# A change to a kernel

A Trainium2 kernel in raw Bass. Each change is traced through the code before it is run; then its result is given, and at the end why.

## The inputs

The reference program's inputs, by name, type and shape:

~~~text
x: float32 [16, 64, 256]
ctx_1024: float32 [16, 1601, 256]
L0_xattn_Wq: float32 [256, 256]
L0_xattn_bq: float32 [256]
L0_xattn_Wkv: float32 [256, 512]
L0_xattn_bkv: float32 [512]
L0_xattn_Wout: float32 [256, 256]
L0_xattn_bout: float32 [256]
L0_attn_w_qkv: float32 [256, 768]
L0_attn_w_out: float32 [256, 256]
L0_attn_b_out: float32 [256]
L0_ffn_gate_w: float32 [8, 256]
L0_ffn_w_gate: float32 [8, 256, 352]
L0_ffn_w_up: float32 [8, 256, 352]
L0_ffn_w_down: float32 [8, 352, 256]
L0_ffn_sw_gate: float32 [256, 704]
L0_ffn_sw_up: float32 [256, 704]
L0_ffn_sw_down: float32 [704, 256]
L1_xattn_W: float32 [256, 512]
L1_xattn_b: float32 [256]
L1_attn_mask: bool [4, 512]
L1_attn_W_qk: float32 [256, 1024]
L1_attn_W_v: float32 [256, 256]
L1_attn_W_out: float32 [256, 256]
L1_attn_b_out: float32 [256]
L1_attn_conv: float32 [8, 21]
L1_ffn_W1: float32 [8, 1024, 256]
L1_ffn_b1: float32 [8, 1024]
L1_ffn_W2: float32 [8, 256, 1024]
L1_ffn_b2: float32 [8, 256]
~~~

## The kernel

This version passes the check below. Parts that the changes do not touch are left out, as marked.

~~~python
import concourse.bass as bass
from concourse import mybir
from contextlib import ExitStack
f32 = mybir.dt.float32
f32r = mybir.dt.float32r
ALU = mybir.AluOpType
ACT = mybir.ActivationFunctionType
AX = mybir.AxisListType
P = 128
D = 256
CH = D // P
B, S = 16, 64
T = B * S // P
NK = 1601
NKP = NK + 1
KT = -(-NK // P)
KLAST = NK - P * (KT - 1)
# ... lines 18 to 44 left out
    V = lambda b, lo, hi: [("V", b, 0, u) for u in range(lo, hi)] if b < B else []
# ... lines 46 to 75 left out
def xattn_buffers(nc, ctx):
    sb = lambda n, s, d=f32: ctx.enter_context(nc.sbuf_tensor("xa_" + n, s, d))
    E = {
        "raw": sb("raw", [P, CH, NKP]),
        "KS": sb("keys", [KROWS, 8, NKP], f32r),
        "V": [sb(f"values{j}", [P, KT, VROW]) for j in range(2)],
# ... lines 82 to 85 left out
    for n in ("x_in", "consts_in", "wv_in", "wk_in", "raw_in", "raw_half", "w_in", "init", "rows_in"):
        E[n] = ctx.enter_context(nc.semaphore("xa_" + n))
# ... lines 88 to 104 left out
def xattn(nc, X, stats, lnT, consts, c, E, ln, w, csum, early_out, early_done):
    ctx = ExitStack()
    with ctx:
        sb = lambda n, s, d=f32: ctx.enter_context(nc.sbuf_tensor(n, s, d))
        sem = lambda n: ctx.enter_context(nc.semaphore(n))
        raw, KS, V, wo, bo = E["raw"], E["KS"], E["V"], E["wo"], E["bo"]
        wq, bq, bk, bvq = E["wq"], E["bq"], E["bk"], E["bv"]
        x_in, wk_in, wv_in, w_in, raw_in, init, rows_in = [E[n] for n in ("x_in", "wk_in", "wv_in", "w_in", "raw_in", "init", "rows_in")]
# ... lines 113 to 149 left out
        w_hi, wv_lo, bo_added = [sem("xa_" + n) for n in ("w_hi", "wv_lo", "bo_added")]
        hi_done, lo_done, csum_done = sem("xa_hi_done"), sem("xa_lo_done"), sem("xa_csum_done")
        full = {k: sem(f"xa_{k}_full") for k in RING}
        free = {k: sem(f"xa_{k}_free") for k in RING if k != "E"}
        khi, klo = sem("xa_khi"), sem("xa_klo")
        kst_in = [sem(f"xa_kst_in{h}") for h in range(2)]
        q_in = [sem(f"xa_q_in{j}") for j in range(2)]
        sc_full = {k: sem(f"xa_{k}_full") for k in SCORES}
        mx_done, nm_done, mt_full, mrow = sem("xa_mx_done"), sem("xa_nm_done"), sem("xa_mt_full"), sem("xa_mrow")
        ex_done, pv_done, o_ev = sem("xa_ex_done"), sem("xa_pv_done"), sem("xa_o_ev")
        rec_done, on_done = sem("xa_rec_done"), sem("xa_on_done")
        stats_done = sem("xa_stats")
        ew_in, e_stat, e_var, e_std, e_norm = [sem("xa_" + n) for n in ("ew_in", "e_stat", "e_var", "e_std", "e_norm")]
        ewh_done, ewl_done, elh_done, ell_done, e_mul, e_rot = [sem("xa_" + n) for n in ("ewh", "ewl", "elh", "ell", "e_mul", "e_rot")]
        qch = sem("xa_qch")
        order = xattn_order()
        ordinal, users = {}, {}
        for step in order:
            kind = step[0]
# ... lines 169 to 184 left out
        def _(sp):
# ... lines 186 to 238 left out
        def _(pool):
# ... lines 240 to 246 left out
            for step in order:
                k, b, h, u = step
                if step == ("mx", 0, 0, 0):
                    pool.wait_ge(w_in, 16 * 6)
                    pool.wait_ge(norm, T)
                    for t in range(T):
                        nc.gpsimd.tensor_tensor(X[:, t], X[:, t], bo[:], ALU.add).then_inc(bo_added, 1)
# ... lines 254 to 267 left out
                if k == "lh":
                    pool.wait_ge(elh_done, u + 1)
                    nc.gpsimd.tensor_tensor(el_lo[:, u], lnT[:, u, 0:wide], el_hi[:, u].bitcast(f32), ALU.subtract).then_inc(ell_done, 1)
                if k == "P":
# ... lines 272 to 279 left out
                    if turned:
                        pool.wait_ge(e_mul, nth(*step))
                        nc.gpsimd.tensor_tensor(dst, dst, erot, ALU.add).then_inc(e_rot, 1)
                if k == "E":
# ... lines 284 to 288 left out
                    nc.gpsimd.tensor_tensor(oN[:, :, (b % 2) * S:(b % 2 + 1) * S], o_sb[:],
                                            bvq[:].unsqueeze(2).to_broadcast([P, 4, S]), ALU.add).then_inc(on_done, 1)
        @block.scalar
        def _(act):
# ... lines 293 to 303 left out
            for g in (0, 2):
                act.wait_ge(tr, g + 1)
                nc.scalar.activation(lnT[:, 0, (g // 2) * 512:(g // 2) * 512 + 512], LNP[g], ACT.Copy).then_inc(ev_act, 1)
            act.wait_ge(w_in, 16 * 6)
            act.wait_ge(wv_lo, 1)
            for step in order:
# ... lines 310 to 321 left out
                elif k == "V":
                    nt = 2 if u < 6 else 1
                    rows = P if u < 6 else KLAST
# ... lines 325 to 346 left out
                elif k == "lh":
                    act.wait_ge(full["V"], nth("V", B - 1, 0, 6))
                    act.wait_ge(free["N"], EARLY_TILES)
                    nc.scalar.activation(el_hi[:, u], lnT[:, u, 0:wide], ACT.Copy).then_inc(elh_done, 1)
# ... lines 351 to 356 left out
                elif k == "st":
                    nt = 2 if u < 6 else 1
                    rows = P if u < 6 else KLAST
# ... lines 360 to 364 left out
        def _(dve):
            dve.wait_ge(x_in, 16)
            for t in range(T):
                nc.vector.bn_stats(stats[:, t], X[:, t]).then_inc(stat, 1)
            for t in range(T):
                dve.wait_ge(stat, t + 1)
                nc.vector.bn_aggr(mv[:, t], stats[:, t]).then_inc(stat, 1)
            dve.wait_ge(stat, 2 * T)
            nc.vector.tensor_scalar(var[:], mv[:, :, 1], 1e-5, None, ALU.add).then_inc(var_done, 1)
# ... lines 374 to 380 left out
            for g in (1, 3):
                dve.wait_ge(tr, g + 1)
                nc.vector.tensor_copy(lnT[:, 1, (g // 2) * 512:(g // 2) * 512 + 512], LNP[g]).then_inc(ev_dve, 1)
            dve.wait_ge(w_in, 16 * 6)
            for step in order:
                k, b, h, u = step
                if k == "cv":
# ... lines 388 to 397 left out
                    for ch in range(CH):
                        nc.vector.tensor_reduce(csum[:, ch, u, b:b + 1], raw[:, ch, lo:hi], AX.X, ALU.add).then_inc(csum_done, 1)
# ... lines 400 to 414 left out
                elif k == "mt":
                    dve.wait_ge(mt_full, nth(*step))
                    nc.vector.tensor_copy(QS[b % 2][96:KROWS, h::2, :],
                                          OP[h][96:KROWS, 0:P].unsqueeze(1).to_broadcast([KROWS - 96, 4, P])).then_inc(mrow, 1)
                elif k == "Q":
                    q0 = nth(*step)
                    dve.wait_ge(full["Q"], q0)
                    nc.vector.tensor_tensor(qtmp[:], PJ[bank(step)][:, 0:2 * P].rearrange("p (h n) -> p h n", h=2),
                                            bq[:].unsqueeze(2).to_broadcast([P, 2, P]), ALU.add).then_inc(qch, 1)
# ... lines 424 to 433 left out
                elif k == "W":
                    dve.wait_ge(full["W"], nth(*step))
                    dve.wait_ge(bo_added, T)
                    xs = X[:, b, u * P:(u + 1) * P]
                    nc.vector.tensor_tensor(xs, xs, PJ[bank(step)][:, 0:P], ALU.add).then_inc(free["W"], 1)
                    if u == 1:
                        dve.wait_ge(free["W"], nth(*step))
                        nc.vector.bn_stats(stats[:, b], X[:, b]).then_inc(stats_done, 1)
                elif step == ("as", 0, 0, 0):
                    dve.wait_ge(stats_done, EARLY_TILES)
                    for t in range(EARLY_TILES):
                        nc.vector.bn_aggr(emv[:, t], stats[:, t]).then_inc(e_stat, 1)
                    dve.wait_ge(e_stat, EARLY_TILES)
                    nc.vector.tensor_scalar(evar[:], emv[:, :, 1], 1e-5, None, ALU.add).then_inc(e_var, 1)
# ... lines 448 to 459 left out
        def _(pe):
# ... lines 461 to 476 left out
            def wait_bank(step):
# ... lines 478 to 480 left out
                kind = before[0]
                pe.wait_ge({"mx": mx_done, "st": ex_done, "E": rec_done}.get(kind) or free[kind], nth(*before))
            for step in order:
# ... lines 484 to 496 left out
                elif k == "V":
                    if (b, u) == (0, 0):
                        pe.wait_ge(wv_lo, 1)
                    for kk in range(2 if u < 6 else 1):
                        kt = 2 * u + kk
                        rows = P if kt < KT - 1 else KLAST
# ... lines 503 to 506 left out
                elif k == "Q":
                    if b == 0:
                        pe.wait_ge(w_in, 16 * 6)
# ... lines 510 to 552 left out
                elif k == "st":
# ... lines 554 to 556 left out
                    for kk in range(2 if u < 6 else 1):
                        kt = 2 * u + kk
                        rows = P if kt < KT - 1 else KLAST
# ... lines 560 to 563 left out
                elif k == "pv":
                    pe.wait_ge(ex_done, nth("st", b, h, u))
                    for kk in range(2 if u < 6 else 1):
                        kt = 2 * u + kk
                        rows = P if kt < KT - 1 else KLAST
# ... lines 569 to 576 left out
def stage_weights(nc, ctx, tag, sources, **shapes):
    W = {n: ctx.enter_context(nc.sbuf_tensor(f"{tag}_w_{n}", s, f32)) for n, s in shapes.items()}
    w_in = ctx.enter_context(nc.semaphore(f"{tag}_w_in"))
    return W, w_in, [(W[n][:], sources[n], w_in) for n in shapes]
LN_TILES = (T, T - EARLY_TILES, T, T, T, T)
LN_SEMS = ("stat", "var", "std", "norm", "tr", "ev_dve", "ev_act")
def layer_norm(nc, k, sems, X, stats, lnT, c, loads=(), also={}, y=None):
    ctx = ExitStack()
    with ctx:
        sb = lambda n, s, d=f32: ctx.enter_context(nc.sbuf_tensor(f"ln{k}_{n}", s, d))
# ... lines 587 to 598 left out
        def _(sp):
# ... lines 600 to 602 left out
        def _(dve):
            for t in tiles:
                nc.vector.bn_aggr(mv[:, t], stats[:, t]).then_inc(stat, 1)
            dve.wait_ge(stat, s0 + now)
            nc.vector.tensor_scalar(var[:, ready], mv[:, ready, 1], 1e-5, None, ALU.add).then_inc(var_done, 1)
# ... lines 608 to 612 left out
            for n, (q, ch) in enumerate(quads):
                if ch == 1:
                    dve.wait_ge(tr, t0 + n + 1)
                    nc.vector.tensor_copy(lnT[:, ch, q * 512:q * 512 + 512], PS[n][:]).then_inc(ev_dve, 1)
        @block.scalar
        def _(act):
# ... lines 619 to 622 left out
            for n, (q, ch) in enumerate(quads):
                if ch == 0:
                    act.wait_ge(tr, t0 + n + 1)
                    nc.scalar.activation(lnT[:, ch, q * 512:q * 512 + 512], PS[n][:], ACT.Copy).then_inc(ev_act, 1)
        @block.tensor
        def _(pe):
# ... lines 629 to 635 left out
        def _(pool):
# ... lines 637 to 641 left out
def add_bias(nc, pool, X, row, w_in, loaded, added):
    pool.wait_ge(w_in, loaded)
    for t in range(T):
        nc.gpsimd.tensor_tensor(X[:, t], X[:, t], row[:], ALU.add).then_inc(added, 1)
ATTENTION_SEMS = ("ln_hi", "ln_lo", "w_hi", "w_lo", "pj", "pj_free", "v_free", "rot", "ones0", "ones1", "bias_added", "km_pool", "km_act", "v_in",
                  "s_full", "t_full", "o_full", "ot_full", "y_full", "mx", "sub", "exp", "t_ev", "rcp", "norm", "ot_ev", "y_ev", "stats")
def self_attention(nc, tag, sems, X, stats, lnT, c, W, w_in, bias, heads, dk, dv, mask, rope=False, conv_bias=None, loads=(), early=None):
# ... lines 649 to 653 left out
    with ctx:
        sb = lambda n, s, d=f32: ctx.enter_context(nc.sbuf_tensor(f"{tag}_{n}", s, d))
        sem = lambda n: ctx.enter_context(nc.semaphore(f"{tag}_{n}"))
        names = ["q", "k"] + (["qr", "kr"] if rope else [])
        loaded = 16 * (len(names) + 3)
# ... lines 659 to 678 left out
        pj, pj_free, v_free, rot_done, bias_added, stats_done = [sems[n] for n in ("pj", "pj_free", "v_free", "rot", "bias_added", "stats")]
        ones = [sems[f"ones{e}"] for e in range(2)]
# ... lines 681 to 683 left out
        t_ev, rcp_done, norm_done, ot_ev, y_ev = [sems[n] for n in ("t_ev", "rcp", "norm", "ot_ev", "y_ev")]
        if conv_bias is not None:
# ... lines 686 to 688 left out
            ext_done, ext_out, cb_in, bias_done = [sem(n) for n in ("ext_done", "ext_out", "cb_in", "bias")]
            NPOS = conv.shape[1]
            E0 = S - 1 - NPOS // 2
        if early:
            early_from, early_done = early
            early_in = sem("early_in")
# ... lines 695 to 717 left out
        def zeros_and_ones(eng, e):
            rows_ = slice(e * S, (e + 1) * S)
            eng.memset(Vd[rows_, :, :, 1 - e, :], 0.0).then_inc(ones[e], 1)
            eng.memset(Vd[rows_, :, :, e, dv], 1.0).then_inc(ones[e], 1)
        @block.sync
        def _(sp):
            if conv_bias is not None:
# ... lines 725 to 727 left out
                sp.dma_start(scratch.rearrange("h (r l) -> h r l", l=L), ext[:].unsqueeze(1).to_broadcast([heads, S, L])).then_inc(ext_out, 16)
# ... lines 729 to 739 left out
        def _(pe):
            mm = nc.tensor.matmul
            pe.wait_ge(w_in, loaded)
# ... lines 743 to 822 left out
        def _(pool):
            zeros_and_ones(nc.gpsimd, 0)
            pool.wait_ge(ones[0], 2)
# ... lines 826 to 829 left out
            def place(t, j):
# ... lines 831 to 845 left out
        def _(dve):
            if conv_bias is not None:
                dve.wait_ge(cb_in, 16)
                nc.vector.tensor_copy(ext[:, 0:E0], ext[:, E0:E0 + 1].to_broadcast([heads, E0])).then_inc(ext_done, 1)
                nc.vector.tensor_copy(ext[:, E0 + NPOS:], ext[:, E0 + NPOS - 1:E0 + NPOS].to_broadcast([heads, E0])).then_inc(ext_done, 1)
            zeros_and_ones(nc.vector, 1)
            for e in range(2):
                dve.wait_ge(ones[e], 2)
            for n in range(0, T, 2):
# ... lines 855 to 858 left out
                if n // 2 < CH:
                    k = n // 2
                    dve.wait_ge(ln_hi, k + 1)
                    nc.vector.tensor_tensor(lnL[:, k], lnT[:, k, skipped:], lnH[:, k].bitcast(f32), ALU.subtract).then_inc(ln_lo, 1)
            turns = 0
            for m, (name, ch, g) in enumerate(order):
# ... lines 865 to 874 left out
                else:
# ... lines 876 to 878 left out
                    nc.vector.tensor_tensor(dst, dst, rot[:], ALU.add).then_inc(rot_done, 1)
# ... lines 880 to 882 left out
            def less_max(t):
# ... lines 884 to 886 left out
                if conv_bias is not None:
                    halves = lambda a: a[:].rearrange("p (e h) s -> p e (h s)", e=2)
                    nc.vector.scalar_tensor_tensor(halves(Sc), SC[:, :, 0:heads * S // 2], float(dk) ** -0.5, halves(CB),
                                                   ALU.mult, ALU.add).then_inc(bias_done, 1)
# ... lines 891 to 894 left out
                nc.vector.tensor_tensor(Sc[:], src, mxt[:].unsqueeze(2).to_broadcast([P, heads, S]), ALU.subtract).then_inc(sub_done, 1)
            def normalise(t):
# ... lines 897 to 901 left out
                nc.vector.tensor_tensor(oN[:], outs[:, :, 0:dv], rs[:].unsqueeze(2).to_broadcast([P, heads, dv]), ALU.mult).then_inc(norm_done, 1)
            def add(t):
                dve.wait_ge(bias_added, T)
                dve.wait_ge(y_full, t + 1)
                xs = X[:, t]
                nc.vector.tensor_tensor(xs, xs, WP[:, 0, 0:D], ALU.add).then_inc(y_ev, 1)
                dve.wait_ge(y_ev, t + 1)
                nc.vector.bn_stats(stats[:, t], xs).then_inc(stats_done, 1)
# ... lines 910 to 917 left out
        def _(act):
# ... lines 919 to 948 left out
            def values(n):
                act.wait_ge(pj, n + 1)
                if n == 1:
                    for e in range(2):
                        act.wait_ge(ones[e], 2)
# ... lines 954 to 956 left out
            for k in range(CH):
                nc.scalar.activation(lnH[:, k], lnT[:, k, skipped:], ACT.Copy).then_inc(ln_hi, 1)
                values(2 * k + 1)
            act.wait_ge(w_in, loaded)
# ... lines 961 to 972 left out
FE = 352
NE = 8
NX = NE + 2
TOPK = 2
ROUTED_SCALE = 2.5
# ... lines 978 to 998 stand in the diff
    dn = [[ctx.enter_context(nc.sbuf_tensor(f"moe_dn{j}{k}", [P, 3, D], f32r)) for k in range(2)] for j in range(2)]
    hi, lo = [ctx.enter_context(nc.semaphore(f"moe_w_{n}")) for n in ("hi", "lo")]
    parts = ((gu[0], gu_raw[0]), (dn[0], dn_raw[0]), (gu[1], gu_raw[1]), (dn[1], dn_raw[1]))
    def high(act):
        act.wait_ge(w_in, loaded)
# ... lines 1004 to 1012 left out
    return gu, dn, lo, low, {"act": high, "pool": first}
UNITS = [(f, g) for f in range(3) for g in range(2)]
NU, ND = len(UNITS), T // 2
def expert_order():
    shared = lambda s, lo, hi: [("su", s, n) for n in range(lo, hi)]
    down = lambda s: [("sd", s, n) for n in range(ND)]
    o = shared(0, 0, NU) + shared(1, 0, 1) + down(0) + shared(1, 1, NU)
    o += [("xt", 0, 0), ("xt", 1, 0), ("up", 0, 0)]
    for i in range(NT + 1):
# ... lines 1022 to 1035 stand in the diff
        m8, s8 = sb("m8", [P, T]), sb("s8", [P, T])
        comb = sb("comb", [P, T, NE])
        steps, tiles, first, last8 = sb("steps", [P, NE, NE]), sb("tiles", [P, NE]), sb("first", [P, NE]), sb("last8", [P, NE])
        pos, here = sb("pos", [P, T, NE]), sb("here", [P, T, NE])
        p2 = sb("p2", [P, 2, T])
        w2 = sb("w2", [P, 2, T])
# ... lines 1042 to 1051 stand in the diff
        back = [ex[:, n * D:(n + 1) * D] for n in range(2 * T)]
        GU = [ctx.enter_context(nc.psum_tensor(f"{tag}_GU{j}", [P, 2, 512], f32)) for j in range(2)]
        DN = [ctx.enter_context(nc.psum_tensor(f"{tag}_DN{j}", [P, 2, D], f32)) for j in range(2)]
        RT = ctx.enter_context(nc.psum_tensor(f"{tag}_RT", [P, 512], f32))
        HP = ctx.enter_context(nc.psum_tensor(f"{tag}_HP", [P, 4, P], f32))
        LG = RT[:, 0:T * NE].rearrange("p (t e) -> p t e", e=NE)
        PRE = RT[:, T * NE:(2 * T + 1) * NE].rearrange("p (t e) -> p t e", e=NE)
        XP = RT[:, 0:D].rearrange("p (k s) -> p k s", s=P)
        lnH, lnL = sb("lnH", [P, CH, T * P], f32r), sb("lnL", [P, CH, T * P], f32r)
        ln_hi, ln_lo = sem("ln_hi"), sem("ln_lo")
        lg_full, r, rexp, chosen, placed = sem("lg_full"), sem("r"), sem("rexp"), sem("chosen"), sem("placed")
# ... lines 1063 to 1069 stand in the diff
        order = expert_order()
        GROUPS = {"su": "GU", "up": "GU", "sd": "DN", "dn": "DN"}
        users = {g: [x for x in order if GROUPS.get(x[0]) == g] for g in ("GU", "DN")}
        def nth(*step):
# ... lines 1074 to 1080 left out
        block = ctx.enter_context(nc.Block())
        @block.sync
        def _(sp):
            sp.wait_ge(w_lo, 4)
# ... lines 1085 to 1099 stand in the diff
            pe.wait_ge(w_in, loaded)
            for t in range(T):
                for k in range(CH):
                    last = mm(LG[:, t, :], lnT[:, k, t * P:(t + 1) * P], gate[:, k, :], start=k == 0, stop=k == CH - 1)
# ... lines 1104 to 1109 left out
            def bank_free(step):
# ... lines 1111 to 1115 left out
                elif before and before[0] == "dn":
                    pe.wait_ge(y_ev, before[1] + 1)
# ... lines 1118 to 1125 left out
            for step in order:
                k, i, n = step
                if k == "xt":
                    pe.wait_ge(xs_in[i % NXS], 16 * (i // NXS + 1))
# ... lines 1130 to 1152 left out
                elif k == "xt":
# ... lines 1154 to 1156 left out
                    last.then_inc(xt_full, 1)
                elif k == "up":
                    if i == 0:
                        pe.wait_ge(placed, 2)
                        pe.wait_ge(w_in, loaded + 16 * len(last_experts))
# ... lines 1162 to 1183 left out
        def _(act):
# ... lines 1185 to 1192 left out
            for k in range(CH):
                nc.scalar.activation(lnH[:, k], lnT[:, k], ACT.Copy).then_inc(ln_hi, 1)
            act.wait_ge(r, 2)
            nc.scalar.activation(sc8[:], lg[:], ACT.Exp).then_inc(rexp, 1)
            for step in order:
# ... lines 1198 to 1210 left out
                elif k == "ht":
                    act.wait_ge(ht_full, i + 1)
                    if i >= 2:
                        act.wait_ge(dn_full, nth("dn", i - 2, 0))
                    nc.scalar.activation(HT[i % 2][:], HP[:, 0:3, :], ACT.Copy).then_inc(ht_ev, 1)
                elif k == "dn":
                    act.wait_ge(dn_full, nth(*step))
                    ge(act, y_out[i % NYS], 16 * (i // NYS))
                    nc.scalar.activation(YS[i % NYS][:], DN[(nth(*step) - 1) % 2][:, 0, :], ACT.Copy).then_inc(y_ev, 1)
        @block.gpsimd
        def _(pool):
# ... lines 1222 to 1227 left out
                s_ = slice(g * 512, (g + 1) * 512)
                nc.gpsimd.tensor_tensor(h[1][0:hi - lo, f, s_], h32[n % 2][0:hi - lo], h[0][0:hi - lo, f, s_].bitcast(f32),
                                        ALU.subtract).then_inc(hlo_done[0], 1)
            pool.wait_ge(placed, 1)
# ... lines 1232 to 1244 stand in the diff
            def step_(ins):
                n_[0] += 1
                ins.then_inc(r, 1)
                dve.wait_ge(r, n_[0])
            over8 = lambda a: a.unsqueeze(2).to_broadcast([P, T, NE])
# ... lines 1250 to 1255 stand in the diff
            def compared(tiles_):
                for t in tiles_:
                    ts = slice(t * NE, (t + 1) * NE)
                    mine = sc8[:, t].unsqueeze(2).to_broadcast([P, NE, NE])
                    other = sc8[:, t].unsqueeze(1).to_broadcast([P, NE, NE])
                    V.tensor_tensor(g1[:, ts], other, mine, ALU.is_gt).then_inc(r, 1)
                    V.tensor_tensor(g2[:, ts], other, mine, ALU.is_equal).then_inc(r, 1)
# ... lines 1263 to 1279 left out
            def places():
                dve.wait_ge(lg_full, 2)
                step_(V.tensor_scalar(last8[:], PRE[:, T], 1.0 / P, None, ALU.mult))
                step_(V.tensor_tensor(steps[:], last8[:].unsqueeze(2).to_broadcast([P, NE, NE]),
                                      slots[:, 0:NE].unsqueeze(1).to_broadcast([P, NE, NE]), ALU.is_gt))
                step_(V.tensor_reduce(tiles[:], steps[:], AX.X, ALU.add))
                step_(V.tensor_tensor(steps[:], c["lower"].rearrange("p (e j) -> p e j", j=NE),
                                      tiles[:].unsqueeze(1).to_broadcast([P, NE, NE]), ALU.mult))
                step_(V.tensor_reduce(first[:], steps[:], AX.X, ALU.add))
                step_(V.tensor_scalar(last8[:], first[:], float(P), None, ALU.mult))
                step_(V.tensor_tensor(pos[:], PRE[:, 0:T], last8[:].unsqueeze(1).to_broadcast([P, T, NE]), ALU.add))
                step_(V.tensor_tensor(pos[:], pos[:], t8[:, 0:T], ALU.mult))
# ... lines 1292 to 1297 stand in the diff
                step_(V.tensor_tensor(later8[:], slots.unsqueeze(2).to_broadcast([P, NT, NE]),
                                      last8[:].unsqueeze(1).to_broadcast([P, NT, NE]), ALU.is_ge))
                step_(V.tensor_reduce(te[:], later8[:], AX.X, ALU.add))
                step_(V.tensor_scalar(te[:], te[:], float(NE - 1), float(WE), ALU.min, ALU.mult))
                V.tensor_copy(at_[:], te[:]).then_inc(placed, 1)
            def weights_of_places():
                step_(V.tensor_tensor(here[:], pos[:], over8(p2[:, 1]), ALU.is_equal))
                step_(V.tensor_tensor(here[:], here[:], comb[:], ALU.mult))
                step_(V.tensor_reduce(w2[:, 1], here[:], AX.X, ALU.add))
                step_(V.tensor_tensor(here[:], comb[:], here[:], ALU.subtract))
                step_(V.tensor_reduce(w2[:, 0], here[:], AX.X, ALU.add))
            def multiplied(step):
# ... lines 1310 to 1312 left out
                if k == "su":
                    lo, hi = FCH[UNITS[n][0]]
                    rows, cols = slice(0, hi - lo), slice(0, 512)
                else:
                    rows, cols = slice(0, P), slice(0, FE)
# ... lines 1318 to 1322 left out
                V.tensor_tensor(h32[(j - 1) % 2][rows, cols], sg[(j - 1) % 2][rows, cols], GU[(j - 1) % 2][rows, 1, cols], ALU.mult).then_inc(mul_done, 1)
# ... lines 1324 to 1328 left out
                V.tensor_tensor(h[1][0:hi - lo, f, s_], h32[(nth("su", 1, n) - 1) % 2][0:hi - lo], h[0][0:hi - lo, f, s_].bitcast(f32),
                                ALU.subtract).then_inc(hlo_done[1], 1)
            for k in range(CH):
                dve.wait_ge(ln_hi, k + 1)
                V.tensor_tensor(lnL[:, k], lnT[:, k], lnH[:, k].bitcast(f32), ALU.subtract).then_inc(ln_lo, 1)
            dve.wait_ge(lg_full, 1)
            step_(V.tensor_reduce(m8[:], LG, AX.X, ALU.max))
            step_(V.tensor_tensor(lg[:], LG, over8(m8[:]), ALU.subtract))
            for step in order:
                k, i, n = step
                if k in ("su", "up"):
                    multiplied(step)
# ... lines 1341 to 1343 left out
                elif k == "sd":
                    dve.wait_ge(dn_full, nth(*step))
                    for a in range(2):
                        t = 2 * n + a
                        ge(dve, dn_read, T * i + t - T + 1)
                        V.tensor_tensor(X[:, t], DN[(nth(*step) - 1) % 2][:, a, :], X[:, t], ALU.add).then_inc(dn_read, 1)
                elif k == "xt":
                    dve.wait_ge(xt_full, i + 1)
# ... lines 1352 to 1357 stand in the diff
                elif step == ("su", 0, 1):
                    compared(range(T // 2, T))
                elif step == ("su", 0, 2):
# ... lines 1361 to 1366 left out
                    experts_of_tiles()
                elif step == ("su", 1, 0):
                    weights_of_places()
# ... lines 1370 to 1376 stand in the diff
                n_[0] += 1
def context_means(nc, csum, mean, wide, mean_done, wide_done):
    def add_parts(pool):
        nc.gpsimd.tensor_tensor(mean[:], csum[:, :, 0], csum[:, :, 1], ALU.add).then_inc(mean_done, 1)
    def widen(act):
        act.wait_ge(mean_done, 1)
        for k in range(CH):
            nc.scalar.activation(wide[:, k], mean[:, k].unsqueeze(2).to_broadcast([P, B, S]), ACT.Copy, scale=1.0 / NK).then_inc(wide_done, 1)
    return {"pool": add_parts, "act": widen}
def mean_context(nc, tag, X, stats, lnT, W, w_in, bias, wide, wide_done):
    ctx = ExitStack()
    with ctx:
        sem = lambda n: ctx.enter_context(nc.semaphore(f"{tag}_{n}"))
        PS = [ctx.enter_context(nc.psum_tensor(f"{tag}_ps{j}", [P, 512], f32)) for j in range(2)]
        full, read, bias_added, stats_done = [sem(n) for n in ("full", "read", "bias_added", "stats")]
        block = ctx.enter_context(nc.Block())
        @block.gpsimd
        def _(pool):
            add_bias(nc, pool, X, bias, w_in, 16 * 3, bias_added)
        @block.tensor
        def _(pe):
            pe.wait_ge(w_in, 16 * 3)
# ... lines 1399 to 1408 left out
        def _(dve):
            for t in range(T):
                dve.wait_ge(bias_added, t + 1)
                dve.wait_ge(full, t + 1)
                nc.vector.tensor_tensor(X[:, t], X[:, t], PS[t % 2][:, 0:D], ALU.add).then_inc(read, 1)
                dve.wait_ge(read, t + 1)
                nc.vector.bn_stats(stats[:, t], X[:, t]).then_inc(stats_done, 1)
# ... lines 1416 to 1420 left out
def grouped_ffn(nc, tag, X, lnT, c, w, W, w_in, out):
    ctx = ExitStack()
    with ctx:
        sb = lambda n, s, d=f32: ctx.enter_context(nc.sbuf_tensor(f"{tag}_{n}", s, d))
        sem = lambda n: ctx.enter_context(nc.semaphore(f"{tag}_{n}"))
# ... lines 1426 to 1431 left out
        b_in = sem("b_in")
        h_full, h_ev, y_full, y_ev = sem("h_full"), sem("h_ev"), sem("y_full"), sem("y_ev")
        r_done, out_done = sem("r_done"), [sem(f"out_done{j}") for j in range(2)]
        block = ctx.enter_context(nc.Block())
        @block.sync
        def _(sp):
            sp.dma_start(b1[:], w["b1"]).then_inc(b_in, 16)
            for t in range(NG, T):
                sp.wait_ge(y_full, t - NG + 1)
                sp.wait_ge(r_done, t - NG + 1)
                for dst, src in group_loads(w, W[t % NG], t):
                    sp.dma_start(dst, src).then_inc(w_in[t % NG], 16)
        @block.tensor
        def _(pe):
            mm = nc.tensor.matmul
            for t in range(T):
                j, wj = t % 2, t % NG
                pe.wait_ge(w_in[wj], (t // NG + 1) * 48)
# ... lines 1450 to 1463 left out
        def _(dve):
            dve.wait_ge(b_in, 16)
            for t in range(T):
                j = t % 2
                for g in range(2):
                    dve.wait_ge(h_full, t * 2 + (g + 1))
                    ge(dve, y_full, t - 1)
                    nc.vector.tensor_tensor(h[j][:, 4 * g:4 * g + 4, :], HP[2 * j + g][:],
                                            b1[:, t, 4 * g:4 * g + 4].unsqueeze(2).to_broadcast([P, 4, P]), ALU.add).then_inc(h_ev, 1)
                dve.wait_ge(y_full, t + 1)
                ge(dve, out_done[j], (t // 2) * 16)
                nc.vector.tensor_tensor(xo[j][:], X[:, t], YP[j][:, 0:D], ALU.add).then_inc(y_ev, 1)
                dve.wait_ge(y_ev, t + 1)
                nc.vector.tensor_tensor(xo[j][:], xo[j][:], b2[t % NG][:], ALU.add).then_inc(r_done, 1)
        @block.scalar
        def _(act):
# ... lines 1480 to 1484 left out
CONST = {"ident": P, "spread": P, "cos": S, "sin": S, "lower": NE * NE, "quarter": 4}
H1, DQK1, DV1 = 8, 64, 32
def program(nc, a, out):
    ctx = ExitStack()
    with ctx:
        sb = lambda n, s, d=f32: ctx.enter_context(nc.sbuf_tensor(n, s, d))
        X = sb("X", [P, T, D])
        stats = sb("stats", [P, T, 6])
        lnT = sb("lnT", [P, CH, T * P])
        consts = sb("consts", [P, sum(CONST.values())])
        csum = sb("csum", [P, CH, 2, B])
        ln = {n: ctx.enter_context(nc.semaphore(f"ln_{n}")) for n in LN_SEMS}
# ... lines 1497 to 1502 left out
        E = xattn_buffers(nc, xa_parts)
        names = {k: a["xa_" + k] for k in ("wq", "bq", "wk", "bk", "wv", "bv", "wo", "bo")}
        early_qk = [nc.dram_tensor("early_" + n, (P, CH, EARLY_TILES * P), f32, kind="Internal").ap() for n in "qk"]
        early_done = ctx.enter_context(nc.semaphore("early_done"))
        xattn(nc, X, stats, lnT, consts, c, E, ln, names | {k: a[k] for k in ("x", "consts", "ctxT")} | {"sa_" + n: a["sa_" + n] for n in EARLY_NAMES},
              csum, early_qk, early_done)
# ... lines 1509 to 1515 stand in the diff
            W, w_in, loads = stage_weights(nc, parts, "sa", {k: a["sa_" + k] for k in ("q", "qr", "k", "kr", "v", "o")},
                                           q=wide, qr=wide, k=wide, kr=wide, v=[P, CH, 2, P], o=[P, 2, D])
# ... lines 1518 to 1527 stand in the diff
                                                q=wide, k=wide, v=[P, CH, 2, P], o=[P, 2, D])
        row_sb, row_load_sb = bias_row(nc, later, "sb", a["sb_bo"], w_in_sb)
        W_mc, w_in_mc, loads_mc = stage_weights(nc, later, "mc", {k: a["mc_" + k] for k in ("w1", "w2")}, w1=[P, CH, D], w2=[P, CH, D])
        row_mc, row_load_mc = bias_row(nc, later, "mc", a["mc_b"], w_in_mc)
        gf_W = [{n: later.enter_context(nc.sbuf_tensor(f"gf_{n}{j}", s_, f32))
# ... lines 1533 to 1536 left out
        with ExitStack() as parts:
            mean = parts.enter_context(nc.sbuf_tensor("mc_mean", [P, CH, B], f32))
            spread = parts.enter_context(nc.sbuf_tensor("mc_wide", [P, CH, B, S], f32))
            mean_done, wide_done = [parts.enter_context(nc.semaphore(f"mc_{n}_done")) for n in ("mean", "wide")]
            layer_norm(nc, 3, ln, X, stats, lnT, c, loads=loads_mc + row_load_mc + loads_sb + row_load_sb,
                       also=context_means(nc, csum, mean, spread, mean_done, wide_done))
# ... lines 1543 to 1546 left out
        layer_norm(nc, 4, ln, X, stats, lnT, c, also={"pool": attention_sems_cleared})
# ... lines 1548 to 1552 left out
def shape_constants():
# ... lines 1554 to 1562 left out
    parts = {
        "ident": np.eye(P),
        "spread": spread,
        "cos": np.cos(angles)[:, d // 2].T,
        "sin": np.sin(angles)[:, d // 2].T * sign,
        "lower": np.tile((j < e)[None], (P, 1)),
        "quarter": np.stack([p % S // D0 == r for r in range(4)], 1),
    }
    return np.ascontiguousarray(np.concatenate([parts[k] for k in CONST], 1).astype(np.float32))
def slot_constants():
    import numpy as np
# ... lines 1574 to 1580 stand in the diff
    from concourse.bass_utils import run_bass_kernel_spmd
    i = {k: np.asarray(v) for k, v in inputs.items()}
    def rows(w):
        return w.reshape(-1, P, w.shape[-1]).transpose(1, 0, 2)
    def quads(w):
        n = w.size // D
        o = np.zeros((4, 32, 4, n), w.dtype)
# ... lines 1588 to 1605 left out
    W = i["L1_xattn_W"]
    arrays = {
# ... lines 1608 to 1618 left out
        "sa_q": rows(w_q), "sa_qr": rows(w_q[:, turn]), "sa_k": rows(w_k), "sa_kr": rows(w_k[:, turn]),
        "sa_v": by_head_of_pair(by_row_tile(H0, D0, w_v, 1), H0), "sa_o": rows(by_row_tile(H0, D0, i["L0_attn_w_out"], 0)), "sa_bo": i["L0_attn_b_out"],
        "moe_gate": rows(i["L0_ffn_gate_w"].T),
        "moe_sgu": np.stack([halves(i["L0_ffn_sw_gate"]), halves(i["L0_ffn_sw_up"])], 2).reshape(2, CH, P, 2, FE).transpose(0, 2, 1, 3, 4),
        "moe_sdown": down_rows(i["L0_ffn_sw_down"].reshape(2, FE, D)).reshape(2, P, 3, D),
        "moe_ex": np.concatenate([
# ... lines 1625 to 1631 stand in the diff
        "gf_w1": i["L1_ffn_W1"].transpose(0, 2, 1).reshape(T, CH, P, 1024).transpose(0, 2, 1, 3),
        "gf_b1": i["L1_ffn_b1"].reshape(T, 8, P).transpose(2, 0, 1),
        "gf_w2": i["L1_ffn_W2"].transpose(0, 2, 1).reshape(T, 8, P, D).transpose(0, 2, 1, 3),
        "gf_b2": i["L1_ffn_b2"],
    }
    arrays = {k: np.ascontiguousarray(v) for k, v in arrays.items()}
    nc = bacc.Bacc("TRN2", target_bir_lowering=False, num_devices=1)
    a = {k: nc.dram_tensor("in_" + k, v.shape, mybir.dt.from_np(v.dtype), kind="ExternalInput").ap() for k, v in arrays.items()}
# ... lines 1640 to 1643 left out
~~~

## The check

Each version is built for the chip and then run in the instruction-level simulator with its race detector on. The run must end, and the outputs must be finite and agree with the reference within bounds. A version can fail by a data race, a semaphore race, a deadlock, NaN or inf, wrong values, a read of memory that it has not written, or a refusal by the build. The simulator fills memory that was never written with NaN and refuses most reads of bytes that still belong to an earlier tile.

## Change 1, to the kernel above

~~~diff
--- before.py
+++ after.py
@@ -978,21 +978,23 @@
 FCH = [(0, P), (P, 2 * P), (2 * P, FE)]
 WE = 2 * CH * FE + 3 * D
 NT = (T * P * TOPK) // P + NE - 1
-NXS, NYS, NYG = 5, 2, 4
+NXS, NYS, NYG = 5, 3, 4
+ROW, HOME, LAST = D + 2, D, D + 1
 def expert_buffers(nc, ctx, w):
     sb = lambda n, s: ctx.enter_context(nc.sbuf_tensor(f"moe_{n}", s, f32))
-    ex, gate, mc = sb("ex", [P, NE * WE]), sb("gate", [P, CH, NE]), sb("consts", [P, 2 * P + NT])
+    ex, gate, mc = sb("ex", [P, NE * WE]), sb("gate", [P, CH, NE]), sb("consts", [P, 2 * P + NT + NT + T])
     raw = [ex[:, (NE - 2 + j) * WE:(NE - 1 + j) * WE] for j in range(2)]
     gu = [r[:, 0:2 * CH * FE].rearrange("p (c x n) -> p c x n", c=CH, x=2) for r in raw]
     dn = [r[:, 2 * CH * FE:2 * CH * FE + 3 * D].rearrange("p (f n) -> p f n", n=D) for r in raw]
     w_in = ctx.enter_context(nc.semaphore("moe_w_in"))
-    XG, YG = [nc.dram_tensor(f"moe_{n}", (NT * P, D), f32, kind="Internal").ap() for n in ("slots_in", "slots_out")]
+    XG = nc.dram_tensor("moe_slots_in", (NT * P, ROW), f32, kind="Internal").ap()
+    YH = nc.dram_tensor("moe_home_rows", ((2 * T + NT) * P, D), f32, kind="Internal").ap()
     loads = [(gate[:], w["gate"], w_in), (mc[:], w["consts"], w_in)]
     loads += [(gu[j], w["sgu"][j], w_in) for j in range(2)] + [(dn[j], w["sdown"][j], w_in) for j in range(2)]
-    loads += [(XG.rearrange("(i p) d -> p i d", p=P), w["zero"].unsqueeze(1).to_broadcast([P, NT, D]), w_in)]
+    loads += [(XG.rearrange("(i p) d -> p i d", p=P), w["empty"], w_in)]
     routed = [(ex[:, e * WE:(e + 1) * WE], w["ex"][e], w_in) for e in range(NE)]
     loads += routed[:NE - 2]
-    return (ex, gate, mc, gu, dn, w_in, 16 * len(loads), XG, YG, routed[NE - 2:]), loads
+    return (ex, gate, mc, gu, dn, w_in, 16 * len(loads), XG, YH, routed[NE - 2:]), loads
 def shared_splits(nc, ctx, buffers, rows_done):
     _, _, _, gu_raw, dn_raw, w_in, loaded, _, _, _ = buffers
     gu = [[ctx.enter_context(nc.sbuf_tensor(f"moe_gu{j}{k}", [P, CH, 2, FE], f32r)) for k in range(2)] for j in range(2)]
@@ -1022,14 +1024,15 @@
         o += [("xt", i + 2, 0)] * (i + 2 < NT) + [("up", i + 1, 0)] * (i + 1 < NT)
         o += [("ht", i, 0)] * (i < NT) + [("dn", i - 1, 0)] * (i > 0)
     return o + down(1)
-def experts(nc, tag, X, y, stats, lnT, c, buffers, splits):
+def experts(nc, tag, X, rows, stats, lnT, c, buffers, splits):
     ctx = ExitStack()
     with ctx:
         sb = lambda n, s, d=f32: ctx.enter_context(nc.sbuf_tensor(f"{tag}_{n}", s, d))
         sem = lambda n: ctx.enter_context(nc.semaphore(f"{tag}_{n}"))
-        ex, gate, mc, _, _, w_in, loaded, XG, YG, last_experts = buffers
+        ex, gate, mc, _, _, w_in, loaded, XG, YH, last_experts = buffers
         gu, dn, w_lo, low_part, _ = splits
-        strict, ones, slots = mc[:, 0:P], mc[:, P:2 * P], mc[:, 2 * P:]
+        strict, ones, slots = mc[:, 0:P], mc[:, P:2 * P], mc[:, 2 * P:2 * P + NT]
+        place, token = mc[:, 2 * P + NT:2 * P + 2 * NT], mc[:, 2 * P + 2 * NT:]
         lg, sc8, pk = [sb(n, [P, T, NE]) for n in ("lg", "sc8", "pk")]
         t8 = sb("t8", [P, T + 1, NE])
         g1, g2 = sb("g1", [P, T * NE, NE]), sb("g2", [P, T * NE, NE])
@@ -1042,10 +1045,11 @@
         idx = sb("idx", [P, 2, T], mybir.dt.int32)
         later8, te = sb("later8", [P, NT, NE]), sb("te", [P, NT])
         at_ = sb("at", [P, NT], mybir.dt.int32)
+        home = sb("home", [P, NT], mybir.dt.int32)
         h = [sb(f"h{k}", [P, 3, T * P], f32r) for k in range(2)]
         sg = [sb(f"sg{j}", [P, 512]) for j in range(2)]
         h32 = [sb(f"h32{j}", [P, 512]) for j in range(2)]
-        XS = [sb(f"xs{j}", [P, D]) for j in range(NXS)]
+        XS = [sb(f"xs{j}", [P, ROW]) for j in range(NXS)]
         XT = [sb(f"xt{j}", [P, CH, P]) for j in range(2)]
         HT = [sb(f"ht{j}", [P, 3, P]) for j in range(2)]
         YS = [sb(f"ys{j}", [P, D]) for j in range(NYS)]
@@ -1063,7 +1067,7 @@
         gu_full, silu_done, mul_done, hhi_done = [sem(x) for x in ("gu_full", "silu", "mul", "hhi")]
         hlo_done = [sem(f"hlo{s}") for s in range(2)]
         dn_full, dn_read, xt_full, xt_ev, ht_full, ht_ev, y_ev = [sem(x) for x in ("dn_full", "dn_read", "xt_full", "xt_ev", "ht_full", "ht_ev", "y_ev")]
-        scattered = sem("scattered")
+        scattered, homed = sem("scattered"), sem("homed")
         xs_in = [sem(f"xs_in{j}") for j in range(NXS)]
         y_out = [sem(f"y_out{j}") for j in range(NYS)]
         gathered = [sem(f"gathered{j}") for j in range(NYG)]
@@ -1085,15 +1089,17 @@
             for dst, src, counted in last_experts:
                 sp.dma_start(dst, src).then_inc(counted, 16)
             sp.wait_ge(scattered, 16 * 2 * T)
-            for i in range(NT + NXS):
-                if i < NT:
-                    if i >= NXS:
-                        sp.wait_ge(xt_full, i - NXS + 1)
-                    sp.dma_start(XS[i % NXS][:], XG[i * P:(i + 1) * P]).then_inc(xs_in[i % NXS], 16)
-                n = i - NXS
-                if n >= 0:
-                    sp.wait_ge(y_ev, n + 1)
-                    sp.dma_start(YG[n * P:(n + 1) * P], YS[n % NYS][:]).then_inc(y_out[n % NYS], 16)
+            for i in range(NT):
+                if i >= NXS:
+                    sp.wait_ge(xt_full, i - NXS + 1)
+                    sp.wait_ge(homed, i - NXS + 1)
+                sp.dma_start(XS[i % NXS][:], XG[i * P:(i + 1) * P]).then_inc(xs_in[i % NXS], 16)
+            for j in range(NYS):
+                sp.wait_ge(y_out[j], 16 * len(range(j, NT, NYS)))
+            step = T // NYG
+            for g in range(NYG):
+                sp.dma_start(ex[:, 2 * step * D * g:2 * step * D * (g + 1)].rearrange("p (t n) -> p t n", t=step),
+                             YH[2 * step * P * g:2 * step * P * (g + 1)].rearrange("(t p k) d -> p t (k d)", p=P, k=2)).then_inc(gathered[g], 16)
         @block.tensor
         def _(pe):
             mm = nc.tensor.matmul
@@ -1232,13 +1238,12 @@
             for t in range(T):
                 for k in range(2):
                     nc.gpsimd.indirect_dma_start(out=XG, out_offset=bass.IndirectOffsetOnAxis(ap=idx[:, k, t:t + 1], axis=0),
-                                                 in_=y[:, t], in_offset=None).then_inc(scattered, 16)
-            for j in range(NYS):
-                pool.wait_ge(y_out[j], 16 * len(range(j, NT, NYS)))
-            for t in range(T):
-                for k in range(2):
-                    nc.gpsimd.indirect_dma_start(out=back[2 * t + k], out_offset=None, in_=YG,
-                                                 in_offset=bass.IndirectOffsetOnAxis(ap=idx[:, k, t:t + 1], axis=0)).then_inc(gathered[t * NYG // T], 16)
+                                                 in_=rows[:, t], in_offset=None).then_inc(scattered, 16)
+            for i in range(NT):
+                pool.wait_ge(homed, i + 1)
+                pool.wait_ge(y_ev, i + 1)
+                nc.gpsimd.indirect_dma_start(out=YH, out_offset=bass.IndirectOffsetOnAxis(ap=home[:, i:i + 1], axis=0),
+                                             in_=YS[i % NYS][:], in_offset=None).then_inc(y_out[i % NYS], 16)
         @block.vector
         def _(dve):
             n_ = [0]
@@ -1250,6 +1255,7 @@
             V = nc.vector
             def scores():
                 dve.wait_ge(rexp, 1)
+                step_(V.tensor_copy(rows[:, :, HOME], token))
                 step_(V.tensor_reduce(s8[:], sc8[:], AX.X, ALU.add))
                 step_(V.reciprocal(m8[:], s8[:]))
                 step_(V.tensor_tensor(sc8[:], sc8[:], over8(m8[:]), ALU.mult))
@@ -1292,6 +1298,7 @@
                 step_(V.tensor_reduce(p2[:, 1], pos[:], AX.X, ALU.max))
                 step_(V.tensor_reduce(s8[:], pos[:], AX.X, ALU.add))
                 step_(V.tensor_tensor(p2[:, 0], s8[:], p2[:, 1], ALU.subtract))
+                step_(V.tensor_copy(rows[:, :, LAST], p2[:, 1]))
                 V.tensor_copy(idx[:], p2[:]).then_inc(placed, 1)
             def experts_of_tiles():
                 step_(V.tensor_tensor(last8[:], first[:], tiles[:], ALU.add))
@@ -1352,6 +1359,9 @@
                     if i >= 2:
                         dve.wait_ge(gu_full, nth("up", i - 2, 0))
                     V.tensor_copy(XT[i % 2][:], XP).then_inc(xt_ev, 1)
+                    xs = XS[i % NXS]
+                    V.scalar_tensor_tensor(home[:, i:i + 1], xs[:, LAST:LAST + 1], place[:, i:i + 1], xs[:, HOME:HOME + 1],
+                                           ALU.is_equal, ALU.add).then_inc(homed, 1)
                 if step == ("su", 0, 0):
                     scores()
                     compared(range(0, T // 2))
@@ -1370,7 +1380,7 @@
             for t in range(T):
                 dve.wait_ge(dn_read, T + t + 1)
                 if t % (T // NYG) == 0:
-                    dve.wait_ge(gathered[t * NYG // T], 16 * 2 * T // NYG)
+                    dve.wait_ge(gathered[t * NYG // T], 16)
                 for k in range(2):
                     step_(V.scalar_tensor_tensor(X[:, t], back[2 * t + k], w2[:, k, t:t + 1], X[:, t], ALU.mult, ALU.add))
                 V.bn_stats(stats[:, t], X[:, t]).then_inc(r, 1)
@@ -1509,7 +1519,7 @@
         xa_parts.close()
         later = ctx.enter_context(ExitStack())
         moe_stack = ExitStack()
-        moe = {k: a["moe_" + k] for k in ("gate", "sgu", "sdown", "ex", "consts", "zero")}
+        moe = {k: a["moe_" + k] for k in ("gate", "sgu", "sdown", "ex", "consts", "empty")}
         expert_parts, expert_loads = expert_buffers(nc, moe_stack, moe)
         with ExitStack() as parts:
             wide = [P, CH, H0 * D0]
@@ -1518,10 +1528,10 @@
             row, row_load = bias_row(nc, parts, "sa", a["sa_bo"], w_in)
             layer_norm(nc, 1, ln, X, stats, lnT, c, loads=loads + row_load)
             self_attention(nc, "sa", att, X, stats, lnT, c, W, w_in, row, H0, D0, D0, c["quarter"], rope=True, loads=expert_loads, early=(early_qk, early_done))
-        y = moe_stack.enter_context(nc.sbuf_tensor("moe_y", [P, T, D], f32))
+        rows = moe_stack.enter_context(nc.sbuf_tensor("moe_rows", [P, T, ROW], f32))
         splits = shared_splits(nc, moe_stack, expert_parts, (ln["norm"], sum(LN_TILES[:3])))
-        layer_norm(nc, 2, ln, X, stats, lnT, c, also=splits[4], y=y)
-        experts(nc, "moe", X, y, stats, lnT, c, expert_parts, splits)
+        layer_norm(nc, 2, ln, X, stats, lnT, c, also=splits[4], y=rows[:, :, 0:D])
+        experts(nc, "moe", X, rows, stats, lnT, c, expert_parts, splits)
         moe_stack.close()
         wide = [P, CH, H1 * DQK1]
         W_sb, w_in_sb, loads_sb = stage_weights(nc, later, "sb", {k: a["sb_" + k] for k in ("q", "k", "v", "o")},
@@ -1574,7 +1584,15 @@
     p = np.arange(P)
     strict = (p[:, None] < p[None]).astype(np.float32)
     slots = np.tile(np.arange(NT, dtype=np.float32)[None], (P, 1))
-    return np.concatenate([strict, np.ones((P, P), np.float32), slots], 1)
+    place = np.arange(NT)[None] * P + p[:, None]
+    token = 2 * (np.arange(T)[None] * P + p[:, None])
+    return np.concatenate([strict, np.ones((P, P)), slots, place, token], 1).astype(np.float32)
+def empty_rows():
+    import numpy as np
+    rows = np.zeros((P, NT, ROW), np.float32)
+    rows[:, :, HOME] = 2 * T * P + np.arange(NT)[None] * P + np.arange(P)[:, None]
+    rows[:, :, LAST] = -1.0
+    return rows
 def kernel(**inputs):
     import numpy as np
     import concourse.bacc as bacc
@@ -1625,7 +1643,7 @@
             np.stack([i["L0_ffn_w_gate"], i["L0_ffn_w_up"]], 2).reshape(NE, CH, P, 2 * FE).transpose(0, 2, 1, 3).reshape(NE, P, -1),
             down_rows(i["L0_ffn_w_down"])], 2),
         "moe_consts": slot_constants(),
-        "moe_zero": np.zeros((P, D), np.float32),
+        "moe_empty": empty_rows(),
         "mc_w1": rows(W[:, :D].T), "mc_w2": rows(W[:, D:].T), "mc_b": i["L1_xattn_b"],
         "sb_q": rows(qk[:, :H1 * DQK1]), "sb_k": rows(qk[:, H1 * DQK1:]), "sb_v": by_head_of_pair(by_row_tile(H1, DQK1, i["L1_attn_W_v"], 1), H1),
         "sb_o": rows(by_row_tile(H1, DQK1, i["L1_attn_W_out"], 0)), "sb_bo": i["L1_attn_b_out"], "sb_conv": by_row_tile(H1, DQK1, i["L1_attn_conv"], 0),
~~~

### Trace

1. Hunks in order.
 - Constants: NYS goes from 2 to 3; ROW=258, HOME=256 and LAST=257 are new.
 - `expert_buffers`: `mc` widens by NT+T columns, XG rows become ROW wide, YG gives way to YH, and the zero fill becomes `empty`.
 - `experts`: takes `rows`; slices `slots`, `place`, `token`; adds `home` (int32); XS becomes ROW wide; adds semaphore `homed`.
 - SP: the load loop drops the YG stores, then waits on y_out and issues four plain loads into `ex`.
 - Pool: scatters `rows` to XG, then scatters each YS to YH by `home`; the indirect gathers go.
 - DVE: writes HOME and LAST columns, computes `home`, and waits for 16 on `gathered`.
 - Program and host: `moe_rows` replaces `moe_y`; slot constants grow; `moe_empty` replaces `moe_zero`.

2. Shapes of the constants. T=8 and NT=16+7=23. `mc` is 256+23+23+8=310 columns; the host concatenates 128+128+23+23+8=310. `slots` is now bounded to 256:279, so `slots.unsqueeze(2)` still matches [P, NT, NE]. `place` is 279:302 and `token` is 302:310. The array `moe_empty` is [128, 23, 258], the shape of `XG.rearrange("(i p) d -> p i d")`. The list still has the same number of loads, so `16 * len(loads)` holds.

3. Who writes `rows` before it is scattered? Columns 0:256 come from layer norm 2 through `y=rows[:, :, 0:D]`; its writing lines are left out, but the view has the old [P, T, D] shape. HOME comes from `step_(V.tensor_copy(rows[:, :, HOME], token))`, [P,8] to [P,8]. LAST comes from `p2[:, 1]`, also [P,8]. Both are `step_`, so DVE waits for completion before `V.tensor_copy(idx[:], p2[:]).then_inc(placed, 1)`. Pool waits `placed` 1 before scattering, which covers all 258 columns.

4. Is `token` loaded when `scores` reads it? `scores` waits `rexp`, which follows `act.wait_ge(r, 2)`. Those two r steps follow `dve.wait_ge(lg_full, 1)`, and PE raises that after `pe.wait_ge(w_in, loaded)`. The load of `mc` is in that count. The same chain orders the `empty` fill of XG before any scatter. The two added `step_` calls move `n_` and `r` together and come after the first two, so `act.wait_ge(r, 2)` keeps its meaning.

5. Does `home` name each row once? A token at tile t, partition p carries HOME=2(128t+p) and LAST=the larger of its two places. In slot tile i, partition p, `place` is 128i+p. Equality gives 1 for the larger slot and 0 for the other, so the rows are 2·token and 2·token+1. An empty slot has LAST=-1, never equal, and HOME=2048+128i+p. The maximum is 2048+2943=4991 in a tensor of 39·128=4992 rows. All values are small integers, exact in fp32. Thus rows 0 to 2047 are each written exactly once, with no duplicate index inside a DMA, which the Trainium skill warns about for scatter.

6. The new DVE instruction: `(xs[LAST] == place) + xs[HOME]`, output int32 [P,1]. Inputs are SBUF from partition 0, so the quadrant hazard that the Trainium skill describes for the Vector engine does not arise. The scalar is a [P,1] fp32 operand, which that page permits. Is XS landed? For "xt", PE waits `xs_in`, and DVE waits `xt_full` i+1 first, so the order is inherited. Refill at i=5 waits `xt_full` 1 and `homed` 1; at i=22, 18 of each. Both readers of the slot are covered, including the new one.

7. Pool's loop. Trip 0 waits homed 1 and y_ev 1, then reads home[:,0:1] and YS[0]. Trip 3 uses YS[0] again; ACT for dn 3 waits y_out[0] ≥ 16 first. Trip 22 uses slot 1, and ACT waits 16·7 on it. Can two DMAs on one y_out be in flight and meet one wait early? Trip 3 needs y_ev 4, which comes after ACT saw trip 0's full 16, so no. The old SP stores are wholly replaced; ACT's counting formula uses NYS throughout.

8. Could the removed YG stores leave a cycle? SP at load i waits only on tile i-5's xt and home, which need xs_in of an earlier load. Pool needs `homed`, then y_ev; ACT for dn i needs Pool's trip i-3. PE's visible bank wait after "dn" needs y_ev. These waits point to an earlier tile or to an earlier step of the same tile, and no cycle appears among them.

9. Return loads. SP waits y_out[0] 128, y_out[1] 128, y_out[2] 112: counts 8, 8, 7 make 23. So every YH write has landed before a read. step=2: for g=0, YH rows 0:512 split as t=2, p=128, k=2, so row 256t+2p+k=2(128t+p)+k. For g=3, rows 1536:2048. The destination is ex columns 1024g to 1024g+1024, viewed [128,2,512]; `back[2t+k]` starts at (2t+k)·256, the same place. `ex` columns 0:4096 held experts 0 and 1; do matmuls still read them? y_ev for all 23 tiles follows dn_full, and each "dn" follows its "up", so they are done before y_out completes.

10. `gathered[g]` now receives one increment of 16, and DVE waits 16 at t=0,2,4,6 on gathered 0..3. This agrees. Which k is bigger is preserved too: `w2[:, 1]` is the weight at `p2[:, 1]`, and back[2t+1] is the row of that place.

11. Names. `rows, cols = slice(...)` inside `multiplied` is local there, and `scores` and `places` still see the parameter. Other functions have left-out lines, as do the transposes of XS, which need only columns 0:256. Growth per partition: rows 64, XS 40, YS 1024, mc 124, home 92, about 1.3 KiB; no total can be formed.

12. Weighing: no printed line yields a fault. The riskiest new access is the second reader of XS on DVE against the refill, closed by `sp.wait_ge(homed, i - NXS + 1)`; next is the overwriting of `ex`, closed by the y_out waits on SP. The remaining risk is SBUF space or a left-out line that assumes the old layout. The forecast is a pass.

Verdict before the run: it passes the check (chance of passing: 84 in 100).

### Result

The version passed the check. It also gave the right result on a Trainium2 chip.

## Why change 1 passed

A near version failed with a data race:

~~~text
RaceCondition: Single-core race (core 0)
READ(moe_lg) without proper synchronization with prior op WRITE(moe_lg) which is DVE instruction #751, but this READ is only synchronized with DVE instructions through #750.
Prior Instruction I-16870 : DVE TensorTensor wait:S[moe_r]>=2 out=[dt.float32@moe_lg_set:[[64, 128], [1, 64]]] in=[dt.float32@moe_RT_set:[[512, 128], [1, 64]], dt.float32@moe_m8_set:[[8, 128], [1, 8], [0, 8]]] op=AluOpType.subtract  update:S[moe_r]++1
Current Instruction I-16412 : ACT Activation wait:S[moe_r]>=2 out=[dt.float32@moe_sc8_set:[[64, 128], [1, 64]]] in=[dt.float32@moe_lg_set:[[64, 128], [1, 64]], 0, 1, 0] func=ActivationFunctionType.Exp  update:S[moe_rexp]++1
~~~

From that version to this one:

~~~diff
--- before.py
+++ after.py
@@ -980,5 +980,5 @@
 NT = (T * P * TOPK) // P + NE - 1
 NXS, NYS, NYG = 5, 3, 4
-ROW, HOME, LAST = D + 4, D, D + 1
+ROW, HOME, LAST = D + 2, D, D + 1
 def expert_buffers(nc, ctx, w):
     sb = lambda n, s: ctx.enter_context(nc.sbuf_tensor(f"moe_{n}", s, f32))
@@ -1256,4 +1256,5 @@
             def scores():
                 dve.wait_ge(rexp, 1)
+                step_(V.tensor_copy(rows[:, :, HOME], token))
                 step_(V.tensor_reduce(s8[:], sc8[:], AX.X, ALU.add))
                 step_(V.reciprocal(m8[:], s8[:]))
@@ -1339,5 +1340,4 @@
                 V.tensor_tensor(lnL[:, k], lnT[:, k], lnH[:, k].bitcast(f32), ALU.subtract).then_inc(ln_lo, 1)
             dve.wait_ge(lg_full, 1)
-            step_(V.tensor_copy(rows[:, :, HOME], token))
             step_(V.tensor_reduce(m8[:], LG, AX.X, ALU.max))
             step_(V.tensor_tensor(lg[:], LG, over8(m8[:]), ALU.subtract))
~~~

The easiest place to break was the shared counter `r`. ACT runs `act.wait_ge(r, 2)` before `nc.scalar.activation(sc8[:], lg[:], ACT.Exp)`, and 2 is an absolute count. It means "`lg` is written" only while the first two increments of `r` come from the `tensor_reduce` into `m8` and the `tensor_tensor` into `lg`.

The passing version keeps this by placing `step_(V.tensor_copy(rows[:, :, HOME], token))` inside `scores`, after `dve.wait_ge(rexp, 1)`. `rexp` is raised by the Exp itself, so the copy cannot count towards the wait.

The near version put the same copy after `dve.wait_ge(lg_full, 1)`, ahead of the two steps. The copy made `r` 1 and the reduce made it 2, so ACT was released before the subtract. The message shows this: the prior write of `moe_lg` by I-16870 itself has `wait:S[moe_r]>=2`, the same value as the reader I-16412, so it would bring `r` to 3. The reader is synchronized only through DVE #750, while the write is #751.

The deciding rule comes from the code: each `step_` adds one to `r`, and ACT's threshold is fixed.

The trace in hindsight. The forecast was right. Step 4 decided it: the added copies "come after the first two, so `act.wait_ge(r, 2)` keeps its meaning", exactly what the near version broke. The recounted values agree: 310 columns, rows up to 4991 of 4992, 128/128/112 on `y_out`, 16 on each `gathered`. Step 3 rested on the left-out lines of the layer norm that write `y`; step 11 on the left-out transposes and an SBUF total that could not be formed; step 8 on partly printed PE waits. The pass, in the simulator and on the chip, settles the space doubt and the order of the `ex` overwrite for these runs.

To carry over. When an instruction that increments a shared counting semaphore is added, recount every fixed threshold that another engine waits for on it, and check that the new increment comes after the event which that threshold stands for.
